# A change to a kernel

A Trainium2 kernel in raw Bass. Each change is traced through the code before it is run; then its result is given, and at the end why.

## The inputs

From the reference program:

~~~python
kernel_name = 'mk_xattn_seq_d2_seqx_r2_98df86'
~~~

The reference program's inputs, by name, type and shape:

~~~text
x: float32 [16, 256, 512]
ctx_1024: float32 [16, 256, 512]
mask_BxSxS2_bk0: bool [16, 256, 256]
L0_xattn_qn_w: float32 [512]
L0_xattn_qn_b: float32 [512]
L0_xattn_cn_w: float32 [512]
L0_xattn_cn_b: float32 [512]
L0_xattn_n2_w: float32 [512]
L0_xattn_n2_b: float32 [512]
L0_xattn_q_w: float32 [512, 512]
L0_xattn_kv_w: float32 [512, 1024]
L0_xattn_proj_w: float32 [512, 512]
L0_xattn_proj_b: float32 [512]
L0_xattn_fc1_w: float32 [512, 2048]
L0_xattn_fc1_b: float32 [2048]
L0_xattn_fc2_w: float32 [2048, 512]
L0_xattn_fc2_b: float32 [512]
L1_xattn_Wq1: float32 [16, 512, 32]
L1_xattn_Wk1: float32 [16, 512, 32]
L1_xattn_Wv1: float32 [16, 512, 32]
L1_xattn_Wq2: float32 [16, 512, 32]
L1_xattn_Wk2: float32 [16, 512, 32]
L1_xattn_Wv2: float32 [16, 512, 32]
L1_xattn_ln1_g: float32 [512]
L1_xattn_ln1_b: float32 [512]
L1_xattn_ln2_g: float32 [512]
L1_xattn_ln2_b: float32 [512]
L1_xattn_ln3_g: float32 [512]
L1_xattn_ln3_b: float32 [512]
L1_xattn_fc1_w: float32 [512, 512]
L1_xattn_fc1_b: float32 [512]
L1_xattn_fc2_w: float32 [512, 512]
L1_xattn_fc2_b: float32 [512]
~~~

## The kernel

This version passes the check below. Parts that the changes do not touch are left out, as marked.

~~~python
import math
from contextlib import ExitStack
import numpy as np
import concourse.bass as bass
from concourse import mybir
F32 = mybir.dt.float32
F32R = mybir.dt.float32r
BF16 = mybir.dt.bfloat16
I32 = mybir.dt.int32
U8 = mybir.dt.uint8
ALU = mybir.AluOpType
ACT = mybir.ActivationFunctionType
AX_X = mybir.AxisListType.X
P = 128
B, S, C = 16, 256, 512
# ... lines 16 to 19 left out
TT = S // P
# ... lines 21 to 32 left out
class Chain:
# ... lines 34 to 41 left out
    def done(self, ins):
        ins.then_inc(self.sem, 1)
        self.k += 1
# ... lines 45 to 83 left out
class Common:
    def __init__(self, nc):
# ... lines 86 to 92 left out
        self.keep = r("rows_that_count", [P, B * TT])
# ... lines 94 to 114 left out
def attention_phase(nc, kind, x_src, ctx_src, mask_src, dst, mats, vecs, common, last):
# ... lines 116 to 133 left out
    ident, keep = common.ident, common.keep
# ... lines 135 to 138 left out
    if masked_ctx:
        x_in = rest("x_in", [P, TT, C])
# ... lines 141 to 174 left out
    else:
# ... lines 176 to 178 left out
        x_in = rest("x_in", [P, TT, C])
# ... lines 180 to 214 left out
    if cross:
        m0 = r("m0", [P, TT])
# ... lines 217 to 240 left out
    where = dict(zip(
# ... lines 242 to 244 left out
        banks(nc, kind, {
            "mask": ("scores0", "scores1", "scores2", "scores3", "probsT", "attended", "work0", "work1"),
            "causal": ("scores0", "scores1", "work1", "attended", "scores2", "scores3", "work0", "probsT"),
            "cross": ("scores0", "scores1", "work0", "attended", "scores2", "scores3", "work1", "probsT")}[kind])))
# ... lines 249 to 286 left out
    def sync(sp):
        def load_rows(b, first=False):
# ... lines 289 to 295 left out
            if by_quads:
                for q in range(QUADS):
                    sp.dma_start(x_in[q * QUAD:(q + 1) * QUAD].rearrange("p t (a f) -> p (t a) f", f=P),
                                 quadrant_tokens(x_src, b, q)).then_inc(s["x_loaded"], IT)
            else:
                sp.dma_start(x_in[:], tokens(x_src, b)).then_inc(s["x_loaded"], IT)
# ... lines 302 to 312 left out
        def rows_to_see(b):
# ... lines 314 to 316 left out
            sp.dma_start(x_in[:], tokens(x_src, b)).then_inc(s["x_loaded"], IT)
# ... lines 318 to 327 left out
        def normed_by_quads(b):
            hold(sp, s["x_ready"], 4 * (b + 1), s)
            for to, t in zip(normed_at, (x_in, c_in)):
# ... lines 331 to 401 left out
        def turn(b, prev=True, nxt=True, after=True, late=True):
            ending = cross and not nxt
            if ending and b == B - 1:
                sp.wait_ge(s["t_ps"], NP * B)
                sp.wait_ge(s["x_seen"], B)
                sp.dma_start(x_in[:], tokens(x_src, B - 1)).then_inc(s["last_loaded"], IT)
# ... lines 408 to 438 left out
        yield from turn(0, prev=False, late=False)
# ... lines 440 to 447 left out
        yield from turn(B, nxt=False, after=False)
# ... lines 449 to 454 left out
    def gpsimd(pool):
# ... lines 456 to 483 left out
        def normalise(b):
# ... lines 485 to 487 left out
            for i in range(4):
                t = (x_in if i < 2 else c_in)[:, i % 2]
# ... lines 490 to 530 left out
            ins.then_inc(s["e0_in"], 1)
        def power(b, i):
            n = n_norms * (b - 1) + i + 1
            pool.wait_ge(s["lnvar"], n)
            pool.tensor_tensor(rstd[i][:], rstd[i][:], common.half[:, 0:TT], ALU.pow).then_inc(s["lnrstd"], 1)
            hold(pool, s["lnrstd"], n, s)
        def residual(b, res=res):
            hold(pool, s["post_ps"], 2 * b, s)
            for t in range(TT):
                pool.tensor_tensor(res[:, t], res[:, t], g_rep[:], ALU.mult).then_inc(s["res_gained"], 1)
            for t in range(TT):
                pool.wait_ge(s["res_gained"], TT * (b - 1) + t + 1)
                ins = pool.tensor_tensor(res[:, t], res[:, t], b_rep[:], ALU.add)
            ins.then_inc(s["res_shifted"], 1)
        def last_norm(b):
            i = n_norms - 1
            power(b, i)
            if causal:
                hold(pool, stored, IT * (b - 1) + 1, s)
            for t in range(TT):
                ins = pool.tensor_scalar(y[:, t], (y if cross else res)[:, t], minus_mean[i][:, t:t + 1],
                                         rstd[i][:, t:t + 1], ALU.add, ALU.mult)
                ins.then_inc(s["normed"], 1)
            pool.wait_ge(s["normed"], TT * b)
            if causal:
                pool.sem_inc(s["res_free"], 1)
        def last_gain(b):
            gain, shift = (g3, b3) if cross else (g_rep, b_rep)
            for t in range(TT):
                pool.tensor_tensor(y[:, t], y[:, t], gain[:], ALU.mult).then_inc(s["gained"], 1)
            for t in range(TT):
                pool.wait_ge(s["gained"], TT * (b - 1) + t + 1)
                ins = pool.tensor_tensor(y[:, t], y[:, t], shift[:], ALU.add)
            ins.then_inc(s["out_ready"], 1)
            pool.wait_ge(s["out_ready"], b)
        def turn(b, prev=True, cur=True, nxt=True):
            if masked_ctx:
                if nxt:
                    normalise(b + 1)
                elif cur:
                    yield ROOM
                if prev:
                    add_bias(b)
                if nxt:
                    gain(b + 1, 0)
                    gain(b + 1, 1)
                    gain(b + 1, 2)
                    turned_hi(b + 1, 0)
                    turned_hi(b + 1, 1)
                    gain(b + 1, 3)
                    turned_hi(b + 1, 2)
                    turned_hi(b + 1, 3)
                if not cur:
                    yield ROOM
                return
            if causal:
                if cur:
                    query0(b, 1)
                    query0(b, 2)
                    if not nxt:
                        yield ROOM
                else:
                    yield ROOM
                    yield ROOM
                if cur:
                    query0(b, 3)
                if nxt:
                    query0(b + 1, 0)
                if prev:
                    last_norm(b)
                if not nxt:
                    yield ROOM
                if prev:
                    last_gain(b)
                return
# ... lines 606 to 614 stand in the diff
                                       ).then_inc(s["tail_rstd"], 1)
                return
            if prev:
                query0(b, 2)
            if nxt and prev:
                masked_context(b + 1)
            if prev:
                power(b, 0)
            if prev:
                query0(b, 3)
                residual(b)
            if not prev:
                matrix_hi(3)
                matrix_hi(4)
            if nxt:
                query0(b + 1, 0)
                query0(b + 1, 1)
            if prev and nxt:
                last_norm(b)
                last_gain(b)
        if masked_ctx:
            half = common.half[:, 0:TT]
            pool.wait_ge(s["first_var"], 1)
            pool.tensor_tensor(rstd[:, 0:TT], rstd[:, 0:TT], half, ALU.pow).then_inc(s["first_rstd"], 1)
            pool.wait_ge(s["first_rstd"], 1)
            pool.tensor_tensor(first_bias[:], minus_mean[:, 0:TT], rstd[:, 0:TT], ALU.mult).then_inc(s["first_rstd"], 1)
            pool.wait_ge(s["var_ready"], 1)
            pool.tensor_tensor(rstd[:, TT:], rstd[:, TT:], half, ALU.pow).then_inc(s["rstd_ready"], 1)
            pool.wait_ge(s["rstd_ready"], 1)
            for t in range(TT):
                pool.tensor_scalar(c_in[:, t], c_in[:, t], minus_mean[:, TT + t:TT + t + 1],
                                   rstd[:, TT + t:TT + t + 1], ALU.add, ALU.mult).then_inc(s["x_ready"], 2)
            for k in range(NP):
                turned_hi(0, k)
            constants()
            yield OPENED
        if causal:
            yield OPENING
            query0(0, 0)
            yield OPENED
        if cross:
            masked_context(0)
            yield OPENING
            query0(0, 0)
            yield OPENING
            query0(0, 1)
            yield OPENING
            masked_context(1)
            query0(0, 2)
            yield OPENING
            query0(0, 3)
            yield OPENED
        if masked_ctx:
            pool.wait_ge(s["columns_ready"], 1)
            pool.wait_ge(s["bias_loaded"], IT)
        yield from turn(0, prev=False)
        if not masked_ctx:
            pool.wait_ge(s["vec_loaded"], IT * NV)
        with pool.Fori(1, B - 1) as b:
            yield from turn(b)
        if lengths:
            pool.wait_ge(common.s["past_causal" if cross else "past_mlp"], 4)
            last.clear()
        yield from turn(B - 1, nxt=False)
        yield from turn(B, cur=False, nxt=False)
        if cross:
            pool.wait_ge(common.s["past_cross"], 4)
            s.clear()
    def scalar(act):
        def matrix_hi(i, quarters=range(KC)):
            act.wait_ge(s[f"stage_loaded{i}"], IT)
            for k in quarters:
                act.activation(W[i][:, 0, k], raw[i][:, k], ACT.Copy, scale=-SCALE if i == 0 else 1.0
                               ).then_inc(s["w_hi_done"], 1)
        def turned(b, k):
# ... lines 690 to 737 left out
        def attended(b, c, n=1):
            act.wait_ge(s["av_done"], KC * b + c + n)
            act.wait_ge(s["nan_done"], KC * b + c + n)
            for i in range(n):
                at = S * ((c + i) % 2)
                act.activation(OT[(c + i) % 2][:], O[:, at:at + S], ACT.Identity,
                               bias=nan0[:, (c + i) % KC:(c + i) % KC + 1]).then_inc(s["ot_done"], 1)
# ... lines 745 to 838 left out
        def causal_turn(b, prev, cur, nxt):
# ... lines 840 to 850 left out
            if cur and prev:
                attended(b, -2, 2)
            elif prev:
                attended(b, -1)
            if cur:
# ... lines 856 to 901 left out
                attended(b, 0, 2)
# ... lines 903 to 912 left out
            if cur:
# ... lines 914 to 921 left out
                if not nxt:
                    attended(b, 2)
# ... lines 924 to 934 left out
        def cross_end(b):
            copy(b, -1)
            attended(b, -1)
# ... lines 938 to 940 left out
        def cross_turn(b, prev, cur, nxt):
# ... lines 942 to 946 left out
            if prev:
                attended(b, -2, 2)
# ... lines 949 to 997 left out
            if cur:
                copy(b, 9)
                attended(b, 0, 2)
# ... lines 1001 to 1008 left out
            if cur:
# ... lines 1010 to 1014 left out
                if not nxt:
                    attended(b, 2)
# ... lines 1017 to 1033 left out
        if masked_ctx:
            act.wait_ge(s["first_rstd"], 2)
            for t in range(TT):
                act.activation(x_in[:, t], x_in[:, t], ACT.Identity, scale=rstd[:, t:t + 1],
# ... lines 1038 to 1097 left out
    def vector(dve):
        head = {"mask": 6, "causal": 9, "cross": 13}[kind]
        per = {"mask": 4, "causal": 13, "cross": 19}[kind]
        chain = Chain(dve, s["chain"], head, per)
# ... lines 1102 to 1107 left out
        def turn_over(b, k):
# ... lines 1109 to 1139 left out
            dve.transpose(turned_rows(b, k).rearrange("p c (a j) -> p c a j", j=QUAD),
                          x_in[:].rearrange("p t (a i c) -> p c (t a) i", a=4, c=KC)[:, 2 * k:2 * k + 2]
                          ).then_inc(s["t_ps"], 1)
        def front(b):
            dve.wait_ge(s["x_loaded"], IT * (b + 1))
            if masked_ctx and isinstance(b, int) and b == 0:
                for i, sem in enumerate((s["first_var"], s["var_ready"])):
# ... lines 1147 to 1149 left out
                    for t in range(TT):
                        ins = dve.bn_stats(stats[:, TT * i + t, :], (c_in if i else x_in)[:, t])
# ... lines 1152 to 1159 left out
            elif masked_ctx:
                dve.wait_ge(s["c_loaded"], IT * (b + 1))
                for i in range(4):
                    ins = dve.bn_stats(stats[:, i, :], (x_in if i < 2 else c_in)[:, i % 2])
                chain.done(ins)
# ... lines 1165 to 1167 left out
                chain.done(ins)
# ... lines 1169 to 1171 left out
            else:
                chain.done(dve.tensor_reduce(big[:], x_in[:], AX_X, ALU.max, apply_absolute_value=True))
# ... lines 1174 to 1194 left out
        def cuts(b, c):
# ... lines 1196 to 1203 left out
            chain.done(dve.reciprocal(nan0[:, one], lens[:, one]))
# ... lines 1205 to 1231 left out
        def over_sums(b, p):
            dve.wait_ge(s["exp_done"], UNITS * b + 2 * HC * (p + 1))
            chain.done(dve.reciprocal(rs[:], sums[:, p]))
            chain.wait()
            dve.tensor_copy(rs32[:], rs[:].unsqueeze(3).to_broadcast([P, TT, 2 * HC, DH])).then_inc(s["rs_done"], 1)
        def normed(b, p):
# ... lines 1238 to 1241 left out
        def attended(b, c, n=1):
            dve.wait_ge(s["z_ps"], KC * b + c + n)
            c = c % KC
            some, at = slice(HC * (c % 2), HC * (c % 2 + n)), S * (c % 2)
            own = rs[:, :, some]
            chain.done(dve.reciprocal(own, sums[:, c // 2, :, some]))
            chain.wait()
            chain.done(dve.tensor_tensor(own, own, m_cur[:].unsqueeze(2).to_broadcast([P, TT, HC * n]), ALU.mult))
            chain.wait()
            dve.tensor_tensor(z[:, :, c * P:(c + n) * P].rearrange("p t (h d) -> p t h d", h=HC * n),
                              O[:, at:at + n * S].rearrange("p (t h d) -> p t h d", t=TT, h=HC * n),
                              own.unsqueeze(3).to_broadcast([P, TT, HC * n, DH]), ALU.mult).then_inc(s["z_done"], n)
        def ln_var(b, i):
            for t in range(TT):
                ins = dve.bn_aggr(mv[:, t, :], stats[:, t, :])
            chain.done(ins)
            chain.wait()
            dve.tensor_scalar(minus_mean[i][:], mv[:, :, 0], -1.0, None, ALU.mult)
            dve.tensor_scalar(rstd[i][:], mv[:, :, 1], EPS, None, ALU.add).then_inc(s["lnvar"], 1)
# ... lines 1261 to 1269 left out
        def shift_parts():
            dve.wait_ge(s["vec_loaded"], IT * NV)
            dve.wait_ge(s["stage_loaded3"], IT)
            chain.done(dve.tensor_scalar(shift[:], raw[3][:, 0], gb_col[:, 1, 0:1], None, ALU.mult))
            for k in range(1, KC):
# ... lines 1275 to 1277 left out
                if k < KC - 1:
                    chain.done(ins)
# ... lines 1280 to 1283 left out
        def add_z(b):
# ... lines 1285 to 1288 left out
            chain.done(ins)
        def row_stats():
# ... lines 1291 to 1293 left out
            chain.done(ins)
# ... lines 1295 to 1323 left out
        def fed(b, t):
            if t == 0:
                dve.wait_ge(stored, IT * (b - 1) + 1)
                dve.wait_ge(s["res_shifted"], b)
            dve.wait_ge(s["proj_ps"], TT * (b - 1) + t + 1)
            dve.tensor_tensor(y[:, t], W0[:], f2b[:], ALU.add).then_inc(s["proj_read"], 1)
            dve.wait_ge(s["proj_read"], TT * (b - 1) + t + 2)
            chain.done(dve.scalar_tensor_tensor(out=y[:, t], in0=y[:, t], scalar=m0[:, t:t + 1],
                                                in1=res[:, t], op0=ALU.mult, op1=ALU.add))
            chain.wait()
            chain.done(dve.bn_stats(stats[:, t, :], y[:, t]))
            if t == TT - 1:
                chain.hold(s)
                dve.sem_inc(s["res_free"], 1)
        def rows_kept(b):
            chain.done(dve.tensor_copy(m_cur[:], m_next[:]))
            if causal:
                chain.done(dve.tensor_copy(keep[:, bass.ds(b * TT, TT)], m_next[:]))
            chain.hold(s)
        def mask_turn(b, prev, cur, nxt, after=True):
# ... lines 1344 to 1351 left out
            if prev:
                normed(b, -1)
# ... lines 1354 to 1382 left out
            normed(b, 0)
# ... lines 1384 to 1412 left out
                dve.sem_inc(s["chain"], 2)
                chain.k += 2
        def causal_turn(b, prev, cur, nxt):
# ... lines 1416 to 1429 left out
            if cur and prev:
                attended(b, -2, 2)
            elif prev:
                attended(b, -1)
# ... lines 1434 to 1442 left out
            if not cur:
# ... lines 1444 to 1446 left out
                ln_var(b, 0)
# ... lines 1448 to 1473 left out
            if prev:
                row_stats()
                ln_var(b, 0)
            attended(b, 0, 2)
# ... lines 1478 to 1490 left out
            else:
                yield ROOM
                attended(b, 2)
# ... lines 1494 to 1500 left out
        def cross_turn(b, prev, cur, nxt, after):
# ... lines 1502 to 1508 left out
            if prev:
                attended(b, -2, 2)
            if cur and prev:
                rows_kept(b)
            if nxt and prev:
                rows_seen(b + 1)
            if prev:
                add_z(b)
            if cur and prev:
                minima(b, 1)
            if prev:
                row_stats()
                ln_var(b, 0)
            if cur:
                cuts(b, 2)
            if prev:
                normed_rows(b)
            if cur:
                qk_lo(b, 3)
            if nxt and not prev:
                turned(b + 1, 0)
                turned(b + 1, 1)
                shift_parts()
            if cur:
                minima(b, 2, (0, 1))
            if nxt and prev:
                turned(b + 1, 0)
            if prev:
                post_lo(b, 0)
                post_lo(b, 1)
            if cur:
                minima(b, 2, (2, 3))
            if nxt and prev:
                turned(b + 1, 1)
            if prev:
                chain.done(dve.tensor_copy(m0[:], keep[:, bass.ds((b - 1) * TT, TT)]))
                chain.wait()
            if nxt and not prev:
                turned(b + 1, 2)
                turned(b + 1, 3)
            if cur:
                cuts(b, 3)
            if nxt and prev:
                turn_over(b + 1, 2)
            if prev:
                hidden_parts(b, 0)
            if nxt and prev:
                turn_over(b + 1, 3)
            if nxt and prev:
                turned(b + 1, 2)
                turned(b + 1, 3)
            if cur:
                attended(b, 0, 2)
            if cur and prev:
                minima(b, 3, (0, 1))
            if prev:
                hidden_parts(b, 1)
            else:
                shift_through()
                matrix_lo(3)
            if cur:
                minima(b, 3, (2, 3) if prev else range(HC))
            if nxt and not prev:
                matrix_lo(4, (0, 1))
                qk_lo(b + 1, 0)
                matrix_lo(4, (2, 3))
            if nxt and after:
                turn_over(b + 2, 0)
                turn_over(b + 2, 1)
            if nxt and prev:
                qk_lo(b + 1, 0)
            if prev:
                fed(b, 0)
            if cur and not nxt:
                attended(b, 2)
# ... lines 1584 to 1592 stand in the diff
            if prev and nxt:
                ln_var(b, 1)
        def last_sums():
            dve.wait_ge(s["exp_done"], UNITS * B)
            own = rs[:, :, HC:]
            chain.done(dve.reciprocal(own, sums[:, 1, :, HC:]))
            chain.wait()
            chain.done(dve.tensor_tensor(own, own, m_cur[:].unsqueeze(2).to_broadcast([P, TT, HC]), ALU.mult))
            chain.wait()
        def last_rows(c0, c1):
            dve.wait_ge(s["last_loaded"], IT)
            dve.wait_ge(s["z_done"], KC * (B - 1) + c1 + 1)
            for t in range(TT):
                ins = dve.tensor_tensor(x_in[:, t, c0 * P:c1 * P], x_in[:, t, c0 * P:c1 * P], z[:, t, c0 * P:c1 * P],
                                        ALU.add)
            chain.done(ins)
            chain.wait()
            for t in range(TT):
                for c in range(c0, c1):
                    ins = dve.bn_stats(last_stats[:, t, c, :], x_in[:, t, c * P:(c + 1) * P])
# ... lines 1613 to 1619 stand in the diff
                              rs[:, :, HC:].unsqueeze(3).to_broadcast([P, TT, HC, DH]), ALU.mult
                              ).then_inc(s["z_done"], 1)
            last_rows(KC - 1, KC)
            for t in range(TT):
                ins = dve.bn_aggr(mv[:, t, :], last_stats[:, t].rearrange("p k s -> p (k s)"))
            chain.done(ins)
            chain.wait()
            chain.done(dve.tensor_scalar(minus_mean[0][:], mv[:, :, 0], -1.0, None, ALU.mult))
# ... lines 1628 to 1641 stand in the diff
                dve.tensor_copy(hT[0][:, m, :], h32[:, m, :]).then_inc(s["f1_hi"], 1)
                dve.wait_ge(s["f1_hi"], n)
                dve.tensor_tensor(hT[1][:, m, :], h32[:, m, :], hT[0][:, m, :].bitcast(F32), ALU.subtract
                                  ).then_inc(s["f1_lo"], 1)
            dve.wait_ge(s["res_shifted"], b)
            for t in range(TT):
                ins = dve.scalar_tensor_tensor(out=x_in[:, t], in0=f2b[:], scalar=m0[:, t:t + 1], in1=x_in[:, t],
                                               op0=ALU.mult, op1=ALU.add)
            chain.done(ins)
            chain.wait()
            for t in range(TT):
                dve.wait_ge(s["proj_ps"], TT * (b - 1) + t + 1)
                chain.done(dve.scalar_tensor_tensor(out=c_in[:, t], in0=SC[t][:], scalar=m0[:, t:t + 1],
                                                    in1=x_in[:, t], op0=ALU.mult, op1=ALU.add))
                chain.wait()
                chain.done(dve.bn_stats(stats[:, t, :], c_in[:, t]))
                chain.wait()
                chain.done(dve.bn_aggr(mv[:, t, :], stats[:, t, :]))
                chain.wait()
                dve.tensor_scalar(rstd[1][:, t:t + 1], mv[:, t, 1:2], EPS, None, ALU.add).then_inc(s["tail_var"], 1)
                chain.done(dve.scalar_tensor_tensor(out=c_in[:, t], in0=c_in[:, t], scalar=mv[:, t, 0:1],
                                                    in1=g3[:], op0=ALU.subtract, op1=ALU.mult))
            chain.wait()
            for t in range(TT):
                dve.wait_ge(s["tail_rstd"], t + 1)
                dve.scalar_tensor_tensor(out=c_in[:, t], in0=c_in[:, t], scalar=rstd[1][:, t:t + 1], in1=b3[:],
                                         op0=ALU.mult, op1=ALU.add).then_inc(s["tail_ready"], 1)
        def turn(b, prev=True, cur=True, nxt=True, after=True):
            if prev and cur:
                chain.turn(b)
            if cross and not cur:
                cross_end(b)
            elif cross:
                cross_turn(b, prev, cur, nxt, after)
            else:
                yield from mask_turn(b, prev, cur, nxt, after) if masked_ctx else causal_turn(b, prev, cur, nxt)
        dve.sem_inc(s["z_done"], 1)
        dve.sem_inc(s["proj_read"], 1)
        if masked_ctx:
            front(0)
            dve.wait_ge(s["columns_ps"], 1)
            dve.tensor_copy(wcol[:].rearrange("p v k -> p k v"),
                            PT[:, 0:4 * KC].rearrange("p (k v) -> p k v", k=KC)).then_inc(s["columns_ready"], 1)
            matrix_lo(0, (0, 1))
            turned(0, 0)
            turned(0, 1)
            matrix_lo(0, (2, 3))
            turned(0, 2)
            turned(0, 3)
            matrix_lo(1)
            matrix_lo(2)
            mask_floats(0)
            qk_lo(0, 0)
            minima(0, 0)
            front(1)
            qk_lo(0, 1)
            yield OPENED
        if causal:
            dve.wait_ge(last["y_seen"], 1)
            rows_seen(0)
            turn_over(0, 0)
            turn_over(0, 1)
            yield OPENING
            matrix_lo(0)
            yield OPENING
            turned(0, 0)
            turned(0, 1)
            yield OPENING
            matrix_lo(1)
            yield OPENING
            matrix_lo(2)
            yield OPENING
            qk_lo(0, 0)
            cuts(0, 0)
            qk_lo(0, 1)
            yield OPENED
            dve.wait_ge(s["tri_done"], 2)
        if cross:
            for i in range(3):
                for k in range(KC):
                    matrix_lo(i, (k,))
                    yield OPENING
# ... lines 1724 to 1754 left out
        yield from turn(0, prev=False)
# ... lines 1756 to 1765 left out
        yield from turn(B, cur=False, nxt=False)
        if cross:
            dve.sem_inc(common.s["past_cross"], 1)
    def tensor(pe):
        def turn_over(b, k):
            src = x_in if k < 2 else c_in
# ... lines 1772 to 1835 left out
        def turn_probs(b, u):
            n = UNITS * b + u + 1
            h = u % HC
            pe.wait_ge(s["exp_done"], n)
            if h == (2 if u >= 0 and shared(b) else 3):
                probs_free(b, u // HC)
            if h == 3 and (cross and u < 0 or shared(b)):
                pe.wait_ge(s["copied"], n - 1)
            at = 0
            for kt in range(TT):
                for qt in range(TT):
                    if kt * P < WIDTH[qt]:
                        ins = pe.transpose(probs_bank(b, u)[:, at:at + P], prob[:, u % 4, qt, kt * P:(kt + 1) * P],
                                           ident[:])
                        at += P
            ins.then_inc(s["pt_ready"], 1)
        def probs_free(b, c):
            turned_free(b, c)
            if lengths and not (isinstance(b, int) and KC * b + c + 1 >= KC * B):
                pe.wait_ge(s["len_ready"], KC * b + c + 2)
        def turned_free(b, c):
            if c > 0 or not isinstance(b, int) or b > 0:
                pe.wait_ge(s["copied"], UNITS * b + HC * c)
        def attend(b, c, n=1):
            pe.wait_ge(s["z_done"], KC * b + c + 1)
            for c in range(c, c + n):
                pe.wait_ge(s["copied"], UNITS * b + HC * (c + 1))
                if c == 0:
                    pe.wait_ge(s["v_ready"], 2 * b + 2)
                at = S * (c % 2)
                for kt in range(TT):
                    q0 = P if causal and kt else 0
                    for h in range(HC):
                        ins = pe.matmul(O[h * DH:(h + 1) * DH, at + q0:at + S], V[:, kt, HC * (c % KC) + h, :],
                                        probT[:, (HC * c + h) % 8, kt * S:kt * S + S - q0],
                                        start=(kt == 0), stop=(kt == 1))
                ins.then_inc(s["av_done"], 1)
        def attended(b, c, n=1):
            pe.wait_ge(s["ot_done"], KC * b + c + n)
            for i in range(n):
                for qt in range(TT):
                    at = S * (c % 2) + (n * qt + i) * P
                    ins = pe.transpose(O[:, at:at + P], OT[(c + i) % 2][:, qt * P:(qt + 1) * P], ident[:])
            ins.then_inc(s["z_ps"], n)
        def turn_sums(b, p):
            pe.wait_ge(s["rs_done"], 2 * b + p + 1)
            pe.wait_ge(s["ot_done"], 2 * b + p + 1)
            for i in range(2):
                for qt in range(TT):
                    ins = pe.transpose(O[:, i * S + qt * P:i * S + (qt + 1) * P],
                                       rs32[:, qt, HC * i:HC * (i + 1)].rearrange("p h d -> p (h d)"), ident[:])
            ins.then_inc(s["z_ps"], 1)
        def post_turn(b, p, res=res):
            src = res
            for i in range(2):
                for t in range(TT):
                    ch = 2 * p + i
                    ins = pe.transpose(POST_BANK[p][:, i * S + t * P:i * S + (t + 1) * P],
                                       src[:, t, ch * P:(ch + 1) * P], ident[:])
            ins.then_inc(s["post_ps"], 1)
        def project(b, t, half):
            ins = product(pe, project_bank(b, t)[:], lambda k, a: zT[a][:, k, t * P:(t + 1) * P],
                          lambda k, p: W[3][:, p, k, :], half)
            if half:
                ins.then_inc(s["proj_ps"], 1)
        def feed1(b, p, halves=(0, 1)):
            for i in halves:
                m = 2 * p + i
                if p == 0 and i == 0:
                    for half in range(2):
                        pe.wait_ge(s["post_lo"], 2 * (b - 1) + half + 1)
                        product(pe, W1[:, 0:S], lambda k, a: W[3][:, a, k, 0:P], lambda k, q: x2T[q][:, k, :], half)
                    continue
                ins = product(pe, (W0 if p else W1)[:, i * S:(i + 1) * S],
                              lambda k, a: W[3][:, a, k, m * P:(m + 1) * P], lambda k, q: x2T[q][:, k, :])
            if i == 1:
                ins.then_inc(s["f1_ps"], 1)
        def feed2(b, t):
# ... lines 1914 to 1922 stand in the diff
            pe.wait_ge(s["proj_read"], TT * (b - 1) + 1)
            for half in range(2):
                pe.wait_ge(s["post_hi"], 2 * (b - 1) + half + 1)
                for m in range(KC):
                    for k in (2 * half, 2 * half + 1):
                        for a in range(2):
                            pe.matmul(END_BANK[m][:, 0:S], W[3][:, a, k, m * P:(m + 1) * P], x2T[0][:, k, :],
                                      start=(k == 0 and a == 0), stop=False)
            pe.wait_ge(s["post_lo"], 2 * b)
            for m in range(KC):
                for k in range(KC):
                    ins = pe.matmul(END_BANK[m][:, 0:S], W[3][:, 0, k, m * P:(m + 1) * P], x2T[1][:, k, :],
                                    start=False, stop=(k == KC - 1))
                ins.then_inc(s["f1_ps"], 1)
            for t in range(TT):
                for k in range(KC):
                    if t == 0:
                        pe.wait_ge(s["f1_lo"], 2 * (b - 1) + k + 1)
                    for n, (a, p) in enumerate(PASSES):
                        ins = pe.matmul(SC[t][:], hT[a][:, k, t * P:(t + 1) * P], W[4][:, p, k, :],
                                        start=(k == 0 and n == 0), stop=(k == KC - 1 and n == len(PASSES) - 1))
                ins.then_inc(s["proj_ps"], 1)
        def shift_through():
            pe.wait_ge(s["shift_ready"], 1)
            for m in range(KC):
                ins = pe.matmul(W1[:, m:m + 1], shift[:, m * P:(m + 1) * P], ones[:, 0:1].bitcast(F32),
                                start=True, stop=True)
            ins.then_inc(s["bias_ps"], 1)
        def first_product(out, i, lhs, rhs, t_lo):
            for k in range(KC):
                pe.wait_ge(s["w_lo_done"], KC * i + k + 1)
                if k % 2 == 0:
                    pe.wait_ge(s["t_lo"], t_lo + k // 2 + 1)
                for n, (a, c) in enumerate(PASSES):
                    ins = pe.matmul(out, lhs(k, a), rhs(k, c), start=(k == 0 and n == 0),
                                    stop=(k == KC - 1 and n == len(PASSES) - 1))
            return ins
        def scores_taken(b, u):
            pe.wait_ge(s["exp_done"], UNITS * b + u + 1)
        def mask_end(b):
            attend(b, -2, 2)
            yield ROOM
            pe.wait_ge(s["post_lo"], 2 * b - 1)
            project(b, 0, 0)
            turn_sums(b, -1)
            project(b, 1, 0)
            pe.wait_ge(s["post_lo"], 2 * b)
            project(b, 0, 1)
            project(b, 1, 1)
        def mask_turn(b, prev, cur, nxt):
            if prev:
                scores(b, 0)
                attend(b, -2, 2)
                pe.wait_ge(s["qk_lo"], KC * b + 1)
                queries(b, 1)
                keys(b, 1)
            turn_probs(b, 0)
            turn_probs(b, 1)
            if prev:
                turn_sums(b, -1)
            turn_probs(b, 2)
            pe.wait_ge(s["v_ready"], 2 * b + 1)
            values(b, 1, None if prev else 0)
            turn_probs(b, 3)
            scores(b, 1)
            pe.wait_ge(s["qk_lo"], KC * b + 2)
            queries(b, 2)
            keys(b, 2)
            turn_probs(b, 4)
            turn_probs(b, 5)
            if prev:
                pe.wait_ge(s["post_lo"], 2 * b)
                pe.wait_ge(s["v_ready"], 2 * b + 2)
                project(b, 0, 0)
            turn_probs(b, 6)
# ... lines 1998 to 2008 left out
            attend(b, 0, 2)
# ... lines 2010 to 2054 left out
        def causal_turn(b, prev, cur, nxt):
# ... lines 2056 to 2061 left out
            if cur and prev:
                attend(b, -2, 2)
            if not cur:
                attend(b, -1)
                yield ROOM
                yield ROOM
                attended(b, -1)
# ... lines 2069 to 2075 left out
            if prev:
                attended(b, -2, 2)
# ... lines 2078 to 2105 left out
            attend(b, 0, 2)
# ... lines 2107 to 2121 left out
            attended(b, 0, 2)
# ... lines 2123 to 2129 left out
            if not nxt:
                attend(b, 2)
# ... lines 2132 to 2145 left out
            if not nxt:
                attended(b, 2)
# ... lines 2148 to 2151 left out
        def cross_turn(b, prev, cur, nxt):
            if prev:
                turn_probs(b, -1)
                scores(b, 0)
                attend(b, -2, 2)
# ... lines 2157 to 2165 left out
            if prev:
                attended(b, -2, 2)
# ... lines 2168 to 2188 left out
                turn_probs(b, 6)
            elif cur:
                turn_probs(b, 6)
                pe.wait_ge(s["v_ready"], 2 * b + 1)
                values(b, 1, 0)
            if cur and not prev:
                values(b, 1, 1)
                turn_probs(b, 7)
                pe.wait_ge(s["t_lo"], NP * (b + 1) + 2)
                scores(b, 2)
                pe.wait_ge(s["v_ready"], 2 * b + 2)
                turn_over(b + 1, 2)
                pe.wait_ge(s["qk_lo"], KC * (b + 1))
                turn_over(b + 1, 3)
            elif cur:
                turn_probs(b, 7)
                scores(b, 2)
            if prev:
                pe.wait_ge(s["res_done"], b)
                if cur:
                    pe.wait_ge(s["qk_lo"], KC * (b + 1))
                else:
                    pe.wait_ge(s["f1_lo"], 2 * (b - 1))
                post_turn(b - 1, 0)
                pe.wait_ge(s["z_done"], KC * b + 1)
                post_turn(b - 1, 1)
            if cur:
                energies0(b, 3)
                if prev:
                    values(b, 1, 1)
            if prev:
                feed1(b, 0, (0,))
            if cur:
                if not prev:
                    pe.wait_ge(last["z_done"], KC * B + 1)
                attend(b, 0, 2)
                turn_probs(b, 8)
            if prev:
                feed1(b, 0, (1,))
            if cur:
                turn_probs(b, 9)
            if cur:
                turn_probs(b, 10)
            pe.wait_ge(s["v_ready"], 2 * b + 2)
            if prev:
                feed1(b, 1, (0,))
                attended(b, 0, 2)
                feed1(b, 1, (1,))
            else:
                attended(b, 0, 2)
                pe.wait_ge(s["t_lo"], NP * (b + 2))
                shift_through()
            if cur:
                turn_probs(b, 11)
                scores(b, 3)
                if not nxt:
                    attend(b, 2)
            if nxt:
                if prev:
                    pe.wait_ge(s["f1_act"], 2 * (b - 1) + 1)
                    pe.wait_ge(s["t_lo"], NP * (b + 1) + 2)
                else:
                    pe.wait_ge(s["bias_done"], 1)
                queries(b + 1, 0)
                if prev:
                    pe.wait_ge(s["t_lo"], NP * (b + 2))
                keys(b + 1, 0)
            if cur:
                turn_probs(b, 12)
            if prev:
                pe.wait_ge(s["f1_lo"], 2 * b)
                feed2(b, 0)
            else:
                pe.wait_ge(s["bias_done"], 1)
            if cur:
# ... lines 2264 to 2269 stand in the diff
                energies0(b + 1, 0)
            if prev:
                pe.wait_ge(s["proj_read"], TT * (b - 1) + 2)
# ... lines 2273 to 2279 stand in the diff
            elif nxt:
                keys(b + 1, 1, 1)
        def turn(b, prev, cur, nxt):
            if cross and not cur:
                cross_end(b)
            elif cross:
                cross_turn(b, prev, cur, nxt)
            elif masked_ctx and not cur:
                yield from mask_end(b)
            else:
                yield from (mask_turn if masked_ctx else causal_turn)(b, prev, cur, nxt)
        def first_queries():
            first_product(QK_BANK[:, 0:S], 0, lambda k, a: W[0][:, a, k, 0:P], lambda k, p: xT[p][:, k, :], 0)
        def first_keys():
            first_product(QK_BANK[:, S:2 * S], 1, lambda k, a: W[1][:, a, k, 0:P], lambda k, p: cT[p][:, k, :],
                          NP - 2).then_inc(s["qk_ps"], 1)
        def first_values():
            pe.wait_ge(s["w_lo_done"], 3 * KC)
            values(0, 0, 0)
            values(0, 0, 1)
        if masked_ctx:
            pe.wait_ge(s["pool_setup"], 1)
            pe.wait_ge(s["vec_loaded"], IT * NV)
            for k in range(KC):
                for q in range(QUADS):
                    ins = pe.matmul(PT[q * QUAD:(q + 1) * QUAD, 4 * k:4 * k + 4],
                                    ident[:].rearrange("p (i k) -> p k i", k=KC)[:, k], wraw[:, :, q],
                                    start=True, stop=True)
            ins.then_inc(s["columns_ps"], 1)
            turn_over(0, 0)
            turn_over(0, 1)
            pe.wait_ge(s["t_act"], 1)
            turn_over(0, 2)
            pe.wait_ge(s["t_act"], 2)
            turn_over(0, 3)
            first_queries()
            first_keys()
            pe.wait_ge(s["w_lo_done"], 3 * KC)
            values(0, 0, 0)
            scores(0, 0)
            values(0, 0, 1)
            queries(0, 1)
            keys(0, 1)
            yield OPENED
        if causal:
            yield OPENING
            pe.wait_ge(last["gelu"], HID // P * MLP_TURNS)
            first_queries()
            first_keys()
            first_values()
            energies0(0, 0)
            pe.wait_ge(s["qk_lo"], 1)
            queries(0, 1)
            keys(0, 1)
            yield OPENED
        if cross:
            pe.wait_ge(last["v_ready"], 2 * B)
            turn_over(0, 0)
            yield OPENING
            pe.wait_ge(last["qk_lo"], KC * B)
            turn_over(0, 1)
            yield OPENING
            pe.wait_ge(s["t_lo"], 1)
            turn_over(0, 2)
            yield OPENING
            pe.wait_ge(s["t_lo"], 2)
            pe.wait_ge(s["w_lo_done"], KC)
            queries(0, 0)
            yield OPENING
            pe.wait_ge(s["t_lo"], 3)
            turn_over(0, 3)
            yield OPENING
            pe.wait_ge(s["t_lo"], 4)
            pe.wait_ge(s["w_lo_done"], 2 * KC)
            keys(0, 0)
# ... lines 2355 to 2394 left out
def mlp_phase(nc, x_src, dst, normed, w1, w2, n_w, n_b, b1, b2, common, last):
# ... lines 2396 to 2400 left out
    n_t = normed.rearrange("b s c -> (b s) c").rearrange("(n t p) c -> n p t c", t=NT, p=P)
    n_q = normed.rearrange("b s c -> (b s) c").rearrange("(n r) c -> n r c", r=N)
# ... lines 2403 to 2482 left out
    def gpsimd(pool):
# ... lines 2484 to 2486 left out
        def residual(b, first=False):
            if not first:
                pool.wait_ge(stored, IT * b)
                pool.wait_ge(s["y_seen"], b)
            for t in range(NT):
                pool.tensor_tensor(y[:, t], x[:, t], b2r[:], ALU.add).then_inc(s["x_biased"], 1)
# ... lines 2493 to 2496 left out
        residual(0, first=True)
        yield OPENED
        with pool.Fori(0, TURNS - 1) as b:
            power(b + 1)
            residual(b + 1)
# ... lines 2502 to 2757 left out
def two_layers(nc, a, out):
# ... lines 2759 to 2767 left out
    normed = nc.dram_tensor("normed_rows", [B, S, C], F32).ap()
    phases.append(mlp_phase(nc, x1, x2, normed, a["L0_xattn_fc1_w"], a["L0_xattn_fc2_w"], a["L0_xattn_n2_w"],
# ... lines 2770 to 2830 left out
~~~

## The check

Each version is built for the chip and then run in the instruction-level simulator with its race detector on. The run must end, and the outputs must be finite and agree with the reference within bounds. A version can fail by a data race, a semaphore race, a deadlock, NaN or inf, wrong values, a read of memory that it has not written, or a refusal by the build. The simulator fills memory that was never written with NaN and refuses most reads of bytes that still belong to an earlier tile. The race detector takes semaphore waits and drains, with what follows from them, as order. Queue order serves between TensorE's matmuls and transposes, except in the row-tile case below; on another engine it does not order a compute instruction's write after an earlier compute instruction's read, whatever the distance. It also counts as data races, when nothing orders them, two engines on one PSUM bank and 32-partition quadrant, reads included; two matmuls from different row tiles of one tiling mode into one bank and quadrant; and two Pool instructions in which different Q7 cores both read or both write the same 16 partitions, the cores being counted from each operand's start partition. A wait on an engine's compute instruction covers its earlier compute instructions. Most reads of SBUF or PSUM bytes last written under another tensor's name are refused, padding included.

## Change 1, to the kernel above

~~~diff
--- before.py
+++ after.py
@@ -606,9 +606,9 @@
             if not cur:
                 pool.wait_ge(s["end_var"], 1)
                 pool.tensor_tensor(rstd[0][:], rstd[0][:], common.half[:, 0:TT], ALU.pow).then_inc(s["end_rstd"], 1)
+                residual(b, x_in)
                 last_norm(b - 1)
                 last_gain(b - 1)
-                residual(b, x_in)
                 for t in range(TT):
                     pool.wait_ge(s["tail_var"], t + 1)
                     pool.tensor_tensor(rstd[1][:, t:t + 1], rstd[1][:, t:t + 1], common.half[:, 0:1], ALU.pow
@@ -1584,9 +1584,9 @@
             if nxt:
                 cuts(b + 1, 0)
             else:
+                last_sums()
                 last_rows(0, KC - 1)
-                last_sums()
-            if prev:
+            if prev and nxt:
                 fed(b, 1)
             if nxt:
                 qk_lo(b + 1, 1)
@@ -1613,7 +1613,6 @@
             chain.done(ins)
             chain.wait()
         def cross_end(b):
-            chain.done(dve.tensor_copy(m0[:], keep[:, (B - 1) * TT:B * TT]))
             dve.wait_ge(s["z_ps"], KC * B)
             dve.tensor_tensor(z[:, :, C - P:C].rearrange("p t (h d) -> p t h d", h=HC),
                               O[:, S:].rearrange("p (t h d) -> p t h d", t=TT, h=HC),
@@ -1628,14 +1627,16 @@
             dve.tensor_scalar(rstd[0][:], mv[:, :, 1], EPS, None, ALU.add).then_inc(s["end_var"], 1)
             chain.wait()
             dve.wait_ge(s["end_var"], 1)
-            ln_var(b - 1, 1)
             dve.wait_ge(s["end_rstd"], 1)
             for t in range(TT):
                 ins = dve.tensor_scalar(x_in[:, t], x_in[:, t], minus_mean[0][:, t:t + 1], rstd[0][:, t:t + 1],
                                         ALU.add, ALU.mult)
             ins.then_inc(s["res_done"], 1)
+            fed(b - 1, 1)
+            chain.done(dve.tensor_copy(m0[:], keep[:, (B - 1) * TT:B * TT]))
             post_lo(b, 0)
             post_lo(b, 1)
+            ln_var(b - 1, 1)
             for m in range(KC):
                 n = 2 * (b - 1) + m + 1
                 dve.wait_ge(s["f1_act"], n)
@@ -1914,9 +1915,6 @@
             product(pe, W0[:], lambda k, a: hT[a][:, k, t * P:(t + 1) * P],
                     lambda k, p: W[4][:, p, k, :]).then_inc(s["proj_ps"], 1)
         def cross_end(b):
-            turn_probs(b, -1)
-            attend(b, -1)
-            attended(b, -1)
             pe.wait_ge(s["res_done"], b)
             post_turn(b - 1, 0, x_in)
             post_turn(b - 1, 1, x_in)
@@ -2264,6 +2262,11 @@
                 if not nxt:
                     attended(b, 2)
                 turn_probs(b, 13)
+                if not nxt:
+                    turn_probs(b, 14)
+                    turn_probs(b, 15)
+                    attend(b, 3)
+                    attended(b, 3)
             if nxt:
                 pe.wait_ge(s["qk_lo"], KC * (b + 1) + 1)
                 queries(b + 1, 1)
@@ -2273,7 +2276,7 @@
                 feed2(b, 1)
             if nxt and not prev:
                 keys(b + 1, 1, 0)
-            if cur:
+            if nxt:
                 turn_probs(b, 14)
             if nxt and prev:
                 keys(b + 1, 1)
~~~

### Trace

**1. The diff, hunk by hunk.**
- Pool, `not cur`: `residual(b, x_in)` moves ahead of `last_norm(b - 1)` and `last_gain(b - 1)`. It touches x_in, rstd[1], y, res_gained, res_shifted, lnvar, normed and out_ready.
- Vector turn: `last_sums()` now precedes `last_rows(0, KC - 1)`, and `fed(b, 1)` is skipped when `nxt` is false. It touches rs, x_in, W0, y, stats and proj_read.
- Vector `cross_end`, first part: the m0 copy leaves the top.
- Vector `cross_end`, second part: `fed(b - 1, 1)` and the m0 copy come after res_done, and `ln_var(b - 1, 1)` comes after the two `post_lo`.
- Tensor `cross_end`: `turn_probs(b, -1)`, `attend(b, -1)` and `attended(b, -1)` leave.
- Tensor turn: units 14 and 15, `attend(b, 3)` and `attended(b, 3)` are issued before `feed2(b, 1)` when `nxt` is false. The later unit 14 is limited to `nxt`.

**2. Is unit 15 the same work under its new index?** Take b = 15, B = 16. The turn calls `turn_probs(b, ...)` with u = 0..15, so UNITS is 16. `turn_probs(16, -1)` waited for exp_done 256, and `turn_probs(15, 15)` has n = 240 + 16 = 256. The prob slot is -1 % 4 = 3 against 15 % 4 = 3.

The group wait was copied 256 - 4 = 252 and is now 240 + 12 = 252 when `shared(15)` is false. The old call also waited for copied 255 through `cross and u < 0`. The new call has that wait only if `shared(15)` holds. `shared` and `probs_bank` are left out, so whether units 14 and 15 share a bank cannot be settled here.

**3. Does chunk 3 agree with chunk -1?** `attend(15, 3)` waits for z_done 4*15 + 4 = 64. The initial increment, 60 from earlier items, 2 from `attended(b, 0, 2)` and 1 from `attended(b, 2)` give 64. The column offset is S * (3 % 2) = S. The probT slots are (12..15) % 8 = 4..7, equal to (-4..-1) % 8. The copied wait is 256 and ot_done is 64, as before. z_ps ends at 64 = KC * B, which vector `cross_end` waits for.

**4. Can the earlier tensor work deadlock?** `attend(15, 3)` needs the scalar `copy(16, -1)` at the head of scalar `cross_end`, which needs pt_ready from unit 15, issued earlier on the tensor queue. `feed2(15, 1)` now comes after that. The vector queue reaches z_ps 64 without it, because `fed(15, 1)` has left the turn. `fed(15, 0)` still supplies proj_read 2*14 + 2 = 30 for the wait ahead of `feed2(b, 1)`. No cycle appears in the printed lines; the last scalar lines of the turn are left out.

**5. Does `fed(15, 1)` still find its data?** With t = 1 it waits for proj_ps 2*14 + 2 = 30, which `feed2(15, 1)` gives. It reads W0, raises proj_read to 31, and waits for 31. Tensor `cross_end` waits for proj_read TT*(16-1)+1 = 31 before its END_BANK products, so those still follow the read.

The two `post_turn` calls run after res_done 16, possibly beside this read. POST_BANK is defined in lines left out, so an overlap with W0 cannot be excluded or shown.

**6. Is m0 replaced too early?** `fed` multiplies by m0 of item 14, then `chain.wait()` follows that instruction, and bn_stats and `chain.hold(s)` precede the new copy. The copy of `keep[:, (B - 1) * TT:B * TT]` therefore comes after the read. Its first consumer, `in0=f2b[:], scalar=m0`, comes after the waits inside `ln_var`, which cover earlier vector instructions. This closes on `chain.wait()`.

**7. Does the swap of `last_sums` matter?** It writes rs[:, :, HC:] from sums once exp_done is 256. `last_rows(0, 3)` reads x_in and z, not rs. Scores for unit 15 were issued by the tensor queue earlier, and nothing printed makes the last exp depend on `last_rows`.

**8. Does Pool still receive what it waits for?** `residual(16, x_in)` holds for post_ps 32, which `post_turn(15, 1, x_in)` supplies after res_done. Pool already gave end_rstd. `last_norm(15)` then calls `power(15, 1)`; the printed `ln_var(b, 0)` and `ln_var(b, 1)` pairs put n_norms at 2, so it waits for lnvar 2*14 + 2 = 30. The delayed `ln_var(15, 1)` supplies that without waiting for the later Pool work. There is no deadlock.

**9. What does res_shifted now guarantee about rstd[1]?** `ln_var(15, 1)` writes rstd[1] and raises lnvar. Pool then runs `pool.tensor_tensor(rstd[i][:], rstd[i][:], ..., ALU.pow)` with i = 1, and `last_norm` reads `rstd[i][:, t:t + 1]` for t = 0 and 1.

The vector tail later runs `dve.tensor_scalar(rstd[1][:, t:t + 1], mv[:, t, 1:2], EPS, ...)`. Before the change, the wait `dve.wait_ge(s["res_shifted"], b)` came ahead of that write, and Pool raised res_shifted to 16 in `residual`, after `last_norm` had waited for `normed`. The vector write was thus behind every Pool read.

After the change, Pool raises res_shifted to 16 before it enters `last_norm(15)`. The wait says nothing about the pow or the two tensor_scalar reads.

**10. Does another path order them?** After `ln_var`, the vector tail waits for f1_act, f1_hi, res_shifted, its own chain and proj_ps. proj_ps comes from tensor products that wait for post_hi, post_lo, f1_ps consumers and f1_lo. f1_act follows f1_ps on the scalar side. Between `residual` and the end of `last_gain`, Pool's compute instructions increment only lnrstd, normed, gained and out_ready; none of these appears among the printed waits on that path. The tail_rstd wait comes after the write.

The engines are independent processors that meet only through semaphores, as the Trainium skill's architecture page ("The Big Picture") states, so the vector write for t = 0 and Pool's accesses of rstd[1][:, 0] are unordered. The same holds for t = 1, whose write precedes any tail_rstd wait too.

**11. Remaining places.** mv is rewritten by `ln_var` after end_var covers its readers. Its two tensor_scalar reads precede the tail's `chain.wait()`. The tail output uses c_in, and `last_norm` uses y, so those buffers do not meet. stats is refilled only after chain waits.

**12. Weighing.** The printed lines show no cycle and no missing increment. The certain fault is on rstd[1]: Pool's final normalisation of item 14 reads and rewrites it while the vector tail for item 15 overwrites it, since res_shifted was moved ahead of that normalisation. A detector that follows semaphore order should report it on any schedule. Possible bank faults in steps 2 and 5 would fall in the same class. Wrong values could follow on an unlucky timing, but the race is expected to be reported first.

Verdict before the run: it fails with a data race (chance of passing: 4 in 100).

### Result

The version failed with a data race.

~~~text
RaceCondition: Single-core race (core 0)
WRITE(cross_rstd1_187) without proper synchronization with prior op READ(cross_rstd1_187) which is Pool instruction #941, but this WRITE is only synchronized with Pool instructions through #939.
Prior Instruction I-10980 :  PL TensorScalarPtr out=[dt.float32@cross_y_175_set:[[1024, 128], [1, 512]]] in=[dt.float32@cross_y_175_set:[[1024, 128], [1, 512]], dt.float32@cross_minus_mean1_185_set:[[2, 128], [1, 1]], dt.float32@cross_rstd1_187_set:[[2, 128], [1, 1]]] op0=AluOpType.add reverse0=False op1=AluOpType.mult reverse1=False apply_transpose=False is_tensor_scalar_addr=False is_scalar_tensor_tensor=False is_tensor_tensor_scan=False negate_second_output=False  update:S[cross_normed]++1
Current Instruction I-7632 : DVE TensorScalarPtr wait:S[cross_chain]>=311 out=[dt.float32@cross_rstd1_187_set:[[2, 128], [1, 1]]] in=[dt.float32@cross_mv_189_set+1:[[4, 128], [1, 1]], 0.00001] op0=AluOpType.add reverse0=False op1=AluOpType.bypass reverse1=False apply_transpose=False is_tensor_scalar_addr=False is_scalar_tensor_tensor=False is_tensor_tensor_scan=False negate_second_output=False  update:S[cross_tail_var]++1
~~~

## Trying a fix

Steps 9 and 10 found this: Pool #941, the t = 0 read of cross_rstd1_187 in `last_norm(15)`, against the Vector write in the tail, ordered only through #939. A repair must make both tail writes wait for `normed` 30, keeping `residual` early.

~~~diff
--- before.py
+++ after.py
@@ -1660,4 +1660,5 @@
                 chain.done(dve.bn_aggr(mv[:, t, :], stats[:, t, :]))
                 chain.wait()
+                dve.wait_ge(s["normed"], TT * (b - 1))
                 dve.tensor_scalar(rstd[1][:, t:t + 1], mv[:, t, 1:2], EPS, None, ALU.add).then_inc(s["tail_var"], 1)
                 chain.done(dve.scalar_tensor_tensor(out=c_in[:, t], in0=c_in[:, t], scalar=mv[:, t, 0:1],
~~~

`last_norm(15)` raises `normed` by one for each t, to TT * 15 = 30, after its pow and with its reads of `rstd[1]`, so the wait covers all three. Pool gets there from `lnvar` 30 and `post_ps` 32, both independent of the tail writes, so no cycle arises. The remaining risk is a fault the first one hid, such as a bank shared with the moved `fed`, or a left-out user of `m0`. Chance of passing: 85 in 100.

The patched version passed the check.

The pass confirms that the added wait orders both tail writes of `rstd[1]` behind Pool's last normalisation of the item before; the patched version was not run on a chip. It cures the fault and leaves `residual` early. The write for t = 0 also waits for the t = 1 read, which it does not need: `normed` 29 would cover the pow and the t = 0 read, so a repair need not make both writes wait for 30. At t = 1 the second wait adds nothing, since the count was already reached.

## Why change 1 failed

The rule is the one step 10 takes from the Trainium skill's big-picture page: engines run in parallel and synchronise only through semaphores. In the passing kernel `residual` came after `last_norm` and `last_gain`, so `res_shifted` 16 followed Pool's own wait on `normed`. A chip could let the new variance replace a value that Pool still needs; the wrong output itself was not run.

The trace in hindsight. The forecast before the first run was right. Steps 9 and 10 decided it: the first saw that `res_shifted` no longer stood behind `last_norm`, the second that none of `lnrstd`, `normed`, `gained` and `out_ready` is waited for on the vector path.

The recounts agree: `z_done` 1 + 60 + 2 + 1 = 64, `proj_ps` 2*14 + 2 = 30, `proj_read` 31, `lnvar` 30, `post_ps` 32.

The bank doubts of steps 2 and 5 rested on lines left out (`probs_bank`, `shared`, `POST_BANK`). They, like the deadlock checks of steps 4 and 8, are settled for the check by the patched version, which keeps those lines and passes.

To carry over. When a block that raises a semaphore is moved earlier on its queue, list every wait on that semaphore and check whether the buffers it guarded, here `rstd[1]` in the block that was overtaken, are still ordered by another chain of waits before they are next read or overwritten.
